# A change to a kernel

A Trainium2 kernel in raw Bass. Each change is traced through the code before it is run; then its result is given, and at the end why.

## The inputs

From the reference program:

~~~python
kernel_name = 'mk_xattn_ffn_d1_seqx_r4_61b588'
~~~

The reference program's inputs, by name, type and shape:

~~~text
x: float32 [4, 1024, 256]
ctx_1024: float32 [4, 77, 256]
fside_Bx16_0: float32 [4, 16]
L0_xattn_ln1_w: float32 [256]
L0_xattn_ln1_b: float32 [256]
L0_xattn_ln2_w: float32 [256]
L0_xattn_ln2_b: float32 [256]
L0_xattn_Wq: float32 [256, 1024]
L0_xattn_Wkv: float32 [256, 2048]
L0_xattn_Wout: float32 [1024, 256]
L0_ffn_Wr: float32 [256, 9]
L0_ffn_Wg: float32 [9, 256, 704]
L0_ffn_Wu: float32 [9, 256, 704]
L0_ffn_Wd: float32 [9, 704, 256]
~~~

## The kernel

This version passes the check below. Parts that the changes do not touch are left out, as marked.

~~~python
from contextlib import ExitStack
import concourse.bass as bass
from concourse import mybir
F32 = mybir.dt.float32
F32R = mybir.dt.float32r
F16 = mybir.dt.float16
I32 = mybir.dt.int32
U32 = mybir.dt.uint32
ALU = mybir.AluOpType
ACT = mybir.ActivationFunctionType
AX_X = mybir.AxisListType.X
P = 128
B, S, D = 4, 1024, 256
M, H, DH = 77, 16, 64
INNER = H * DH
E, FI = 9, 704
KT = D // P
T = B * S // P
TB = S // P
HK = H * M
EX = E + 1
HKE = HK + EX
DE = D + EX
# ... lines 24 to 26 left out
BM = B * M
CR = (BM + P - 1) // P
EPS = 1e-5
QK_SCALE = float(DH) ** -0.5
BATCH_PARTS = [[(max(r * P, b * M) - r * P, min(r * P + P, b * M + M) - r * P, b)
                for b in range(B) if max(r * P, b * M) < min(r * P + P, b * M + M)] for r in range(CR)]
KV_PIECES = [slice(n * INNER + i * INNER // 2, n * INNER + (i + 1) * INNER // 2) for i in range(2) for n in range(2)]
X_PARTS = [(0, TB), (TB, TB + 6), (TB + 6, 2 * TB), (2 * TB, 3 * TB), (3 * TB, T)]
STATS_DONE = 4
VALS_FROM = 4
STORE_HEADS = 4
STORE_BUFFERS = 4
MIX_AT = 4
LATE_VALS = 4
HEADS_IN_BANK = 512 // M
SCORE_BANKS = [(h, min(h + HEADS_IN_BANK, H)) for h in range(0, H, HEADS_IN_BANK)]
PT_GROUPS = [(c, min(c + 4, KC)) for c in range(0, KC, 4)]
NG = len(PT_GROUPS)
W = 256
WB = W // P
REGION = B * S + W
MAX_TILES = B * S // W
EARLY = 3
EARLY_ROWS = EARLY * W
# ... lines 51 to 57 stand in the diff
ROWS = E * REGION + SPARE
GATE, TOKEN = D, D + 1
ROW = D + 2
FC = (FI + P - 1) // P
FHALF = FI - (FC - 1) * P
FULL = (FC - 1) * P
UNITS = FC // 2
GU = 2 * FI
GUCOLS = KT * GU
WCOLS = GUCOLS + FC * D
PIECES = [(n * FI, (n + 1) * FI) for n in range(2 * KT)] + [(GUCOLS, WCOLS - D), (WCOLS - D, WCOLS)]
assert FHALF * 2 == P and len(PIECES) == 2 * UNITS
UNIT_COLS = [[(2 * u * P, min(2 * u + 2, FC) * P), (FI + FHALF + 2 * u * P, min(FI + FHALF + (2 * u + 2) * P, GU))] for u in range(UNITS)]
WEIGHT_SLOTS = 3
TILES = [(WB, n - EARLY) for n in range(EARLY)]
for pair in range(NP):
    TILES.append((WB, pair))
    if pair in SINGLES_AFTER:
        TILES.append((1, SINGLES_AFTER.index(pair)))
NT = len(TILES)
TILE_UNITS = [UNITS if blocks > 1 else 2 for blocks, _ in TILES]
UNITS_TO = [sum(TILE_UNITS[:t]) for t in range(NT + 1)]
SILUS_TO = [sum(UNITS if blocks > 1 else 1 for blocks, _ in TILES[:t]) for t in range(NT + 1)]
BLOCKS_TO = [sum(blocks for blocks, _ in TILES[:t]) for t in range(NT + 1)]
def is_pair(t):
    return TILES[t][0] > 1
# ... lines 84 to 87 left out
def program(nc, x, ctx_rows, fside, ln1_w, ln1_b, ln2_w, ln2_b, wq, wkv, wout, wr, wg, wu, wd, out):
    valmat_dram = nc.dram_tensor("valmat_dram", (B, H, M, DE), F32).ap()
    expert_in = nc.dram_tensor("expert_in", (ROWS, ROW), F32).ap()
    with ExitStack() as ctx:
# ... lines 92 to 95 left out
        banks = ctx.enter_context(nc.psum_tensor("banks", [P, 8, 512], F32))
        bank = [banks[:, i, :] for i in range(8)]
# ... lines 98 to 101 left out
        hid1_lo = sb("hid1_lo", [P, FC, W], F32R, late)
        res1 = sb("res1", [P, WB, D], F32, late)
        late.close()
        xs = sb("xs", [P, T * D])
        wout_from = T * D - PAIRS * DE
# ... lines 107 to 114 left out
        before = sb("before", [P, P], F16)
# ... lines 116 to 163 left out
        zn = [sb(f"zn{i}", [P, D], F32, att) for i in range(2)]
# ... lines 165 to 175 left out
        c_sb = sb("c_sb", [P, CR, D], F32, prep)
        c_t = sb("c_t", [P, KT, BM], F32, prep)
        mix = sb("mix", [P, KT, D], F32, prep)
# ... lines 179 to 182 left out
        wq_head = sb("wq_head", [P, PAIRS, 2, D], F32, prep)
# ... lines 184 to 219 left out
        hid = [[sb("hid0_hi", [P, FC, W], F32R, ffn), sb("hid0_lo", [P, FC, W], F32R, ffn)],
               [sb("hid1_hi", [P, FC, W], F32R, ffn), hid1_lo]]
        res = [sb("res0", [P, WB, D], F32, ffn), res1]
        tok_gate = [sb(f"tok_gate{i}", [P, WB], F32, ffn) for i in range(2)]
# ... lines 224 to 247 left out
        shifted = sb("shifted", [P, NP], F32, tables)
        start_row = sb("start_row", [P, E], F32, tables)
        rows_end = sb("rows_end", [P, E], F32, tables)
        pair_rows = sb("pair_rows", [P, E], F32, tables)
        single_past = past[:].rearrange("p j e -> p (j e)")[:, 0:NS * SEGS].rearrange("p (k s) -> p k s", s=SEGS)
        single_used = single_room[:].rearrange("p (k s) -> p k s", s=SEGS)
        tables.close()
        wgt_lo.append(sb("wgt_lo1", [P, WCOLS], F32R, ffn))
        ffn.close()
        rows_on.close()
        def gate_up_of(w):
            return w[:, 0:GUCOLS].rearrange("p (k f) -> p k f", k=KT)
        def down_of(w):
            return w[:, GUCOLS:].rearrange("p (c n) -> p c n", c=FC)
        def loaded_weights(slot):
            return wgt[:, slot, :] if isinstance(slot, int) else wgt[:, bass.ds(slot, 1), :].rearrange("p a n -> p (a n)")
        def unit_banks(t, u):
            q = (UNITS_TO[t] + u) % 2
            return banks[:, 2 * q:2 * q + 2, :]
        def turned_tokens(t):
            blocks = TILES[t][0]
            return bank[5 - t % 2][:, 0:KT * blocks * P].rearrange("p (k n) -> p k n", k=KT)
        def tokens_t(t, part):
            return tok_t[t % 2][part][:, :, 0:TILES[t][0] * P]
# ... lines 272 to 277 stand in the diff
            return nc.tensor.matmul(to, a[1], b[0], start=False, stop=last)
        x_loaded = [sem(f"x_loaded{i}") for i in range(len(X_PARTS))]
        ctx_loaded = sem("ctx_loaded")
        wkv_loaded = [sem(f"wkv_loaded{i}") for i in range(len(KV_PIECES))]
        wkv_hi_made = sem("wkv_hi_made")
        wkv_split = sem("wkv_split")
        ctx_made = sem("ctx_made")
        wr_loaded = sem("wr_loaded")
        small_turned = sem("small_turned")
        small_made = sem("small_made")
        act_turned = sem("act_turned")
        dve_turned = sem("dve_turned")
        ctx_hi = sem("ctx_hi")
        ctx_split = sem("ctx_split")
        wq_loaded = sem("wq_loaded")
        wout_loaded = sem("wout_loaded")
        wr_cols_hi = sem("wr_cols_hi")
        wr_cols_split = sem("wr_cols_split")
        small_loaded = sem("small_loaded")
        consts_zero = sem("consts_zero")
        consts_made = sem("consts_made")
        ctx_stats = sem("ctx_stats")
        ctx_rstd = sem("ctx_rstd")
        ctx_normed = sem("ctx_normed")
# ... lines 302 to 383 left out
        hid_ready = sem("hid_ready")
        down_done = sem("down_done")
        res_ready = sem("res_ready")
# ... lines 387 to 402 left out
        def weights_loaded(t, gate_up):
            if not is_pair(t):
# ... lines 405 to 409 left out
        def down_split(t):
            return (early_split, UNITS + 2) if t < EARLY else (weights_split, pieces_to(t + 1))
        def tokens_loaded(t):
            return tok_loaded[t % 2], (t // 2 + 1) * 16
        def prep_bank(n):
            return bank[n % 4]
        def mat_bank(m):
            return bank[4 + m % 4 if m < TURN_AT else LAST_BANKS[m - TURN_AT]]
# ... lines 418 to 452 left out
        def _(sp):
# ... lines 454 to 465 left out
            sp.dma_start(wout_sb[:, :, 0:D], wout.rearrange("(c p) n -> p c n", p=P)).then_inc(wout_loaded, 16)
            tokens = x.rearrange("b (t p) d -> p (b t) d", p=P)
            def load_x(i):
                t0, t1 = X_PARTS[i]
                sp.dma_start(xs[:, t0 * D:t1 * D].rearrange("p (t d) -> p t d", d=D),
# ... lines 471 to 486 left out
            def store_sums(t0, t1, stored=sums_stored):
                sp.wait_ge(att_added, t1)
                sp.dma_start(out[t0 * P:t1 * P, :].rearrange("(t p) d -> p t d", p=P),
                             xs[:, t0 * D:t1 * D].rearrange("p (t d) -> p t d", d=D)).then_inc(stored, 16)
# ... lines 491 to 509 left out
            sp.dma_start(out[B * S:, :].rearrange("(a p) d -> p a d", p=P), blank[:, :, 0:D]).then_inc(sums_stored, 16)
# ... lines 511 to 524 left out
            def load_down(e, to, loaded, needed=None):
                rows = wd[bass.ds(e, 1), :, :].rearrange("a f n -> (a f) n")
                to = down_of(to)
                sp.dma_start(to[:, 0:FC - 1, :], rows[0:FULL, :].rearrange("(c p) n -> p c n", p=P), cond=needed).then_inc(loaded, 16)
                for n in range(2):
                    sp.dma_start(to[n * FHALF:(n + 1) * FHALF, FC - 1, :], rows[FULL:FI, :], cond=needed).then_inc(loaded, 16)
            def load_tokens(t):
                blocks, n = TILES[t]
# ... lines 533 to 536 left out
                table = (tile_table if is_pair(t) else single_table)[0:1, 1, n:n + 1]
                row = sp.value_load(table, min_val=0, max_val=ROWS - blocks * P)
                sp.dma_start(tok[t % 2][:, 0:blocks, :], expert_in[bass.ds(row, blocks * P), :].rearrange("(a p) d -> p a d", p=P)
# ... lines 540 to 591 left out
            sp.wait_ge(early_split, UNITS + 2)
            load_single_gate_up(0)
            load_single_down(0)
            def refill_gate_up(t):
                n = TILES[t][1]
                if is_pair(t) and n + WEIGHT_SLOTS < NP:
                    sp.wait_ge(weights_split, pieces_to(t) + 2 * KT)
                    load_pair_gate_up(n + WEIGHT_SLOTS)
                elif not is_pair(t) and n + 1 < NS:
                    sp.wait_ge(weights_split, pieces_to(t) + 2 * KT)
                    load_single_gate_up(n + 1)
            def refill_down(t):
                n = TILES[t][1]
                if is_pair(t) and n + WEIGHT_SLOTS < NP:
                    sp.wait_ge(weights_split, pieces_to(t + 1))
                    load_pair_down(n + WEIGHT_SLOTS)
                elif not is_pair(t) and n + 1 < NS:
                    sp.wait_ge(weights_split, pieces_to(t + 1))
                    load_single_down(n + 1)
            for t in range(EARLY, NT):
                if t + 1 < NT:
# ... lines 613 to 618 left out
            sp.wait_ge(added, BLOCKS_TO[NT] * 16)
        @block.gpsimd
        def _(pool):
# ... lines 622 to 651 left out
            nc.gpsimd.memset(wq_head[:], 1.0 / D).then_inc(halves_filled, 1)
            pool.wait_ge(consts_made, 10)
            X_CHAIN = 13
            def x_variance(b):
# ... lines 656 to 664 left out
                nc.gpsimd.tensor_scalar(var, var, 4.0 / D, None, ALU.mult).then_inc(x_chain, 1)
# ... lines 666 to 698 left out
            def make_rows(t, c):
# ... lines 700 to 703 left out
                nc.gpsimd.tensor_copy(row[:, 1, 0:D], row[:, 0, 0:D]).then_inc(rows_made, 1)
# ... lines 705 to 736 left out
                    scatter(s - 4, c - 4)
                if s == T + 2:
                    for t in range(2):
                        note(t)
                if not behind and has(s, 3):
                    gate_sum(s - 3, c - 3)
                ahead = s // TB + 1
                if ahead < B:
                    if s % TB == STATS_DONE - 1:
                        x_variance(ahead)
                    elif s % TB == STATS_DONE:
                        x_root(ahead, 0)
                    elif s % TB == STATS_DONE + 1:
                        x_root(ahead, 1)
                    elif s % TB == STATS_DONE + 2:
                        x_offset(ahead)
                        x_lacks(ahead)
            def note(t):
                i, blocks = t % 2, TILES[t][0]
                pool.wait_ge(*tokens_loaded(t))
                nc.gpsimd.tensor_copy(tok_gate[i][:, 0:blocks], tok[i][:, 0:blocks, GATE])
                nc.gpsimd.tensor_copy(tok_id[i][:, 0:blocks], tok[i][:, 0:blocks, TOKEN]).then_inc(tok_noted, 1)
            for s in range(T + 4):
# ... lines 760 to 767 stand in the diff
            pool.wait_ge(tail_row_made, 1)
            for e in range(POOL_TAILS):
                store_tail(pool, e, pool_tails_stored)
            pool.wait_ge(tok_noted, 2)
            pool.wait_ge(sums_stored, 16 * (B + 1))
            pool.wait_ge(last_stored, 16)
            for t in range(NT):
                pool.wait_ge(tok_noted, t + 1)
                add_results(t)
                if t + 2 < NT:
                    note(t + 2)
        @block.scalar
        def _(act):
            def empty(n, to, src):
                act.wait_ge(prep_made, n + 1)
                nc.scalar.activation(to, src, ACT.Copy).then_inc(prep_moved, 1)
            def round_kv(pieces):
                for i in pieces:
                    act.wait_ge(wkv_loaded[i], 16)
                    nc.scalar.activation(wkv_hi[:, :, KV_PIECES[i]], wkv_sb[:, :, KV_PIECES[i]], ACT.Copy).then_inc(wkv_hi_made, 1)
            round_kv(range(1))
            act.wait_ge(small_made, 1)
            act.wait_ge(ctx_made, 1)
            nc.scalar.activation(c_t[:, 0, :], prep_bank(0)[:, 0:BM], ACT.Identity,
                                 bias=ln_cols[:, 1, 0:1], scale=ln_cols[:, 0, 0:1]).then_inc(act_turned, 1)
            act.wait_ge(act_turned, 1)
            nc.scalar.activation(c_parts[0][:, 0, :], c_t[:, 0, :], ACT.Copy).then_inc(ctx_hi, 1)
            act.wait_ge(dve_turned, 1)
            nc.scalar.activation(c_parts[0][:, 1, :], c_t[:, 1, :], ACT.Copy).then_inc(ctx_hi, 1)
            round_kv(range(1, len(KV_PIECES)))
            for c in range(PAIRS):
                act.wait_ge(prep_made, PREP_V + c + 1)
                src = prep_bank(PREP_V + c)
                nc.scalar.activation(v_whole[:, :, c, :], src[:, 0:(CR - 1) * P].rearrange("p (r n) -> p r n", n=P), ACT.Copy)
                nc.scalar.activation(v_last[:, c, :], src[:, (CR - 1) * P:BM], ACT.Copy).then_inc(prep_moved, 1)
# ... lines 803 to 806 left out
            for c in range(PAIRS):
                act.wait_ge(prep_made, PREP_WQ + c + 1)
                for i in range(2):
                    rows = slice(i * DH, (i + 1) * DH)
                    nc.scalar.activation(wq_head[rows, c, i, :], prep_bank(PREP_WQ + c)[rows, 0:D], ACT.Copy)
                if not c:
                    nc.scalar.activation(wr_sum[:], prep_bank(PREP_WQ)[:, DE:DE + EX], ACT.Copy)
                nc.scalar.activation(wout_sb[:, c, D:], prep_bank(PREP_WQ + c)[:, D:DE], ACT.Copy).then_inc(prep_moved, 1)
            for k in range(KT):
                ins = nc.scalar.activation(keymat[0][:, :, k * HKE + HK:(k + 1) * HKE],
                                           wr_sb[:, k, :].unsqueeze(1).to_broadcast([P, B, EX]), ACT.Copy)
            ins.then_inc(wr_cols_hi, 1)
            def val_move(m):
# ... lines 820 to 824 left out
                nc.scalar.activation(staging(n)[0:rows, 2 * c:2 * c + 2, :], val_banks(m)[0:rows], ACT.Copy).then_inc(val_moved[0], 1)
            def normed_plus_one(t, i):
                act.wait_ge(x_off_made, t // TB + 1)
                nc.scalar.activation(zn[i][:], xs[:, t * D:(t + 1) * D], ACT.Identity,
                                     bias=x_off[:, t:t + 1], scale=x_rstd[:, t:t + 1]).then_inc(zn_ready, 1)
            def turn_move(s, c):
                act.wait_ge(turn_done, s + 2)
                nc.scalar.activation(zn_t[(c + 1) % 2][0][:], bank[5][:, 0:KT * P].rearrange("p (k n) -> p k n", n=P),
                                     ACT.Copy).then_inc(turn_moved, 1)
            for m in range(MATS):
# ... lines 835 to 841 left out
                nc.scalar.activation(keymat[0][:, :, at:at + M], mat_bank(m)[:, 0:BM].rearrange("p (b k) -> p b k", b=B),
                                     ACT.Copy).then_inc(mat_hi, 1)
                if m == X_OFF_AT:
                    normed_plus_one(0, 0)
            def softmax_exp(t, c, i):
                act.wait_ge(row_min_made, t * len(SCORE_BANKS) + i + 1)
                h0, h1 = SCORE_BANKS[i]
                for h in range(h0, h1):
                    ins = nc.scalar.activation(prob[c % 2][:, h * M:(h + 1) * M], bank[i][:, (h - h0) * M:(h - h0 + 1) * M],
                                               ACT.Exp, bias=row_min[c % 2][:, h:h + 1], scale=-1.0,
                                               accum_out=row_sum[c % 2][:, h:h + 1])
                ins.then_inc(exp_done, 1)
            def val_round(b, g):
                act.wait_ge(valmat_loaded, (b + 1) * VAL_LOAD)
                nc.scalar.activation(val_chunk(valmat_hi, b, g), val_chunk(valmat_f, b, g), ACT.Copy).then_inc(valmat_hi_made, 1)
            def prob_round(t, c, g):
                act.wait_ge(prob_turned, t * NG + (g + 1))
                c0, c1 = PT_GROUPS[g]
                for rows, m0, m1 in turned_chunks(c0, c1):
                    ins = nc.scalar.activation(prob_t[c % 2][0][0:rows, m0:m1, :],
                                               turned_bank(c, g, rows, m0 - c0, m1 - c0), ACT.Copy)
                ins.then_inc(prob_moved, 1)
            def step(s, c):
# ... lines 865 to 867 left out
                if s == T + 1:
                    tok_move(0)
# ... lines 870 to 884 left out
                    softmax_exp(s, c, 2)
                if has(s, 3):
                    act.wait_ge(gap_ready, s - 2)
                    act.wait_ge(y_rstd_made, s - 2)
                    nc.scalar.activation(gap_exp[(c - 3) % 2][:], gap[(c - 3) % 2][:], ACT.Exp, scale=y_rstd[:]).then_inc(gap_exp_done, 1)
                if s == 1:
                    for g in range(len(VAL_CHUNKS)):
                        val_round(0, g)
                if s == T:
                    for u in range(UNITS):
                        early_round(u)
                elif s == T + 1:
                    early_down_round()
                elif s == T + 2:
                    nc.scalar.activation(row_sum[0][:, 0:1], eps[:], ACT.Silu)
            def tok_move(t):
                act.wait_ge(tok_turned, t + 1)
                nc.scalar.activation(tokens_t(t, 0), turned_tokens(t), ACT.Copy).then_inc(tok_moved, 1)
            def weights_of(t):
                if not is_pair(t):
                    return spare_wgt[:]
                n = TILES[t][1]
                return loaded_weights(act.value_load(tile_table[0:1, 2, n:n + 1], min_val=0, max_val=WEIGHT_SLOTS - 1) if n else 0)
            def round_pieces(t, u, src):
                act.wait_ge(*weights_loaded(t, u < UNITS - 1))
                if u == UNITS - 1 and t > EARLY:
                    act.wait_ge(down_done, t - 1)
                for p0, p1 in PIECES[2 * u:2 * u + 2]:
                    nc.scalar.activation(wgt_hi[half_of(t)][:, p0:p1], src[:, p0:p1], ACT.Copy).then_inc(weights_hi, 1)
            def early_round(u):
                if not u:
                    act.wait_ge(early_gu_loaded, WEIGHT_LOADS)
                hi, src = (gate_up_of(w) for w in (wgt_hi[0], spare_wgt))
                for c0, c1 in UNIT_COLS[u]:
                    ins = nc.scalar.activation(hi[:, :, c0:c1], src[:, :, c0:c1], ACT.Copy)
                ins.then_inc(early_hi, 1)
            def early_down_round():
                act.wait_ge(early_d_loaded, WEIGHT_LOADS)
                for p0, p1 in PIECES[2 * KT:]:
                    nc.scalar.activation(wgt_hi[0][:, p0:p1], spare_wgt[:, p0:p1], ACT.Copy).then_inc(early_hi, 1)
            def silu(t, u):
                q = (UNITS_TO[t] + u) % 2
                act.wait_ge(gu_done, UNITS_TO[t] + u + 1)
                if u < UNITS - 1:
                    nc.scalar.activation(gate_act[q][:], unit_banks(t, u)[:, :, 0:W], ACT.Silu).then_inc(silu_done, 1)
                else:
                    nc.scalar.activation(gate_act[q][:, 0, :], unit_banks(t, u)[:, 0, 0:W], ACT.Silu)
                    nc.scalar.activation(gate_act[q][FHALF:P, 1, :], unit_banks(t, u)[0:FHALF, 1, 0:W], ACT.Silu).then_inc(silu_done, 1)
            def single_silu(t):
                act.wait_ge(gu_done, UNITS_TO[t] + 1)
                nc.scalar.activation(single_act[:], unit_banks(t, 0).rearrange("p b n -> p (b n)")[:, 0:FI], ACT.Silu).then_inc(silu_done, 1)
            def hid_round(t, u):
                q, i = (UNITS_TO[t] + u) % 2, t % 2
                act.wait_ge(hid_made, UNITS_TO[t] + u + 1)
                if u < UNITS - 1:
                    nc.scalar.activation(hid[i][0][:, 2 * u:2 * u + 2, :], hid_f[q][:], ACT.Copy).then_inc(hid_hi, 1)
                else:
                    nc.scalar.activation(hid[i][0][:, FC - 2, :], hid_f[q][:, 0, :], ACT.Copy)
                    nc.scalar.activation(hid[i][0][0:FHALF, FC - 1, :], hid_f[q][0:FHALF, 1, :], ACT.Copy).then_inc(hid_hi, 1)
            def single_hid_round(t):
                i, singles = t % 2, TILES[t][1]
                whole, fifth, half = turned_hid(t)
                act.wait_ge(hid_turned, singles * 2 + 1)
                nc.scalar.activation(hid[i][0][:, 0:FC - 2, 0:P], whole, ACT.Copy).then_inc(hid_hi, 1)
                act.wait_ge(hid_turned, singles * 2 + 2)
                nc.scalar.activation(hid[i][0][:, FC - 2, 0:P], fifth, ACT.Copy)
# ... lines 951 to 973 stand in the diff
            def single_step(t):
                last = t == NT - 1
                src = None if last else weights_of(t + 1)
                single_silu(t)
                if not last:
                    round_pieces(t + 1, 0, src)
                    tok_move(t + 1)
                    round_pieces(t + 1, 1, src)
                res_move(t - 1)
                single_hid_round(t)
                if not last:
                    round_pieces(t + 1, 2, src)
            for s in range(T + 4):
                step(s, s)
            tok_move(1)
            for t in range(NT):
                if t == EARLY:
                    act.wait_ge(fresh_ready, 1)
                    act.wait_ge(pads_zeroed, 1)
                    act.wait_ge(sums_stored, 16 * (B + 1))
                if is_pair(t):
                    pair_step(t)
                else:
                    single_step(t)
            res_move(NT - 1)
        @block.tensor
        def _(pe):
# ... lines 1001 to 1006 left out
            nc.tensor.transpose(bank[2][:, 0:4 * KT], ln_rows[:], ident[0:4 * KT, 0:4 * KT])
            nc.tensor.matmul(bank[2][:, P:P + B * H], ones[0:1, :], side_row[:], start=True, stop=True).then_inc(small_turned, 1)
            pe.wait_ge(ctx_normed, 1)
            for k in range(KT):
                for r in range(CR):
                    rows = context_rows(r)
                    mm = nc.tensor.transpose(bank[k][:, r * P:r * P + rows], c_sb[0:rows, r, k * P:(k + 1) * P],
                                             ident[0:rows, 0:rows])
                mm.then_inc(ctx_made, 1)
            pe.wait_ge(ctx_split, KT)
            def turned_kv(to, c):
                for k in range(KT):
                    mm = product(to[:, 0:BM], [w[:, k, c * P:(c + 1) * P] for w in (wkv_hi, wkv_lo)],
                                 [x[:, k, :] for x in c_parts], k == 0, k == KT - 1)
                return mm
            for c in range(PAIRS):
# ... lines 1023 to 1025 left out
                turned_kv(bank[4 + c % 4], c).then_inc(keys_made, 1)
# ... lines 1027 to 1029 left out
            for n in range(4):
                to = fill(PREP_OUT + n)
                for c in range(4):
                    at = n % 2 * 4 + c
                    mm = nc.tensor.transpose(to[:, c * P:(c + 1) * P], wout_sb[:, at, n // 2 * P:(n // 2 + 1) * P], ident[:])
                mm.then_inc(prep_made, 1)
# ... lines 1036 to 1038 left out
            for c in range(PAIRS):
                to = fill(PREP_WQ + c)
                for k in range(KT):
                    nc.tensor.matmul(to[:, 0:D], wq_sb[:, k, c * P:(c + 1) * P], mix[:, k, :],
# ... lines 1043 to 1047 left out
                for k in range(KT):
                    mm = nc.tensor.matmul(to[:, D:DE], wout_t[:, k, c * P:(c + 1) * P], wr_sb[:, k, :],
                                          start=k == 0, stop=k == KT - 1)
                mm.then_inc(prep_made, 1)
            pe.wait_ge(keys_moved, PAIRS)
            def val(m):
# ... lines 1054 to 1061 left out
                for i in range(2):
                    half = slice(i * DH, (i + 1) * DH)
                    mm = nc.tensor.matmul(val_banks(m)[0:rows, i, :], v_t[r][half, c, :], wout_sb[half, c, :],
                                          start=True, stop=True)
                mm.then_inc(val_made, 1)
            def turn(s, c):
# ... lines 1068 to 1071 left out
                for k in range(KT):
                    mm = nc.tensor.transpose(bank[5][:, k * P:(k + 1) * P], zn[(c + 1) % 2][:, k * P:(k + 1) * P], ident[:])
                mm.then_inc(turn_done, 1)
# ... lines 1075 to 1087 left out
            def scores(s, c, i):
                h0, h1 = SCORE_BANKS[i]
                cols = (h1 - h0) * M + (EX if h1 == H else 0)
                for k in range(KT):
                    at = k * HKE + h0 * M
                    mm = product(bank[i][:, 0:cols], [z[:, k, :] for z in zn_t[c % 2]],
                                 [z[:, s // TB, at:at + cols] for z in keymat], k == 0, k == KT - 1)
                return mm
            def turn_probs(t, c, g):
# ... lines 1097 to 1099 left out
                for m in range(c0, c1):
                    n = P if m < KC - 1 else KLAST
                    mm = nc.tensor.transpose(bank[3 + (c * NG + g) % 2][0:n, (m - c0) * P:(m - c0 + 1) * P],
                                             prob[c % 2][:, m * P:m * P + n], ident[:])
                mm.then_inc(prob_turned, 1)
            def tok_turn(t):
                i, blocks = t % 2, TILES[t][0]
                pe.wait_ge(*tokens_loaded(t))
                if t > 1:
                    pe.wait_ge(tok_split, t - 1)
                    if not is_pair(t - 2):
                        pe.wait_ge(hid_ready, UNITS_TO[t - 1])
                for k in range(KT):
                    for a in range(blocks):
                        mm = nc.tensor.transpose(turned_tokens(t)[:, k, a * P:(a + 1) * P], tok[i][:, a, k * P:(k + 1) * P], ident[:])
                mm.then_inc(tok_turned, 1)
            def unit_free(t, u):
                n = UNITS_TO[t] + u
# ... lines 1118 to 1121 left out
                if u == 1 and t and not is_pair(t - 1):
                    pe.wait_ge(hid_ready, n - 2)
            def gate_up(t, u):
# ... lines 1125 to 1129 left out
                for f in range(2 * u, 2 * u + 2):
                    starts = [(0, f * P), (W, FI + FHALF + f * P)] if f < FC - 1 else [(0, FULL)]
                    for at, col in starts:
                        for k in range(KT):
                            mm = product(unit_banks(t, u)[:, f % 2, at:at + W], [x[:, k, col:col + P] for x in w],
                                         [x[:, k, :] for x in tok_t[i]], k == 0, k == KT - 1)
                mm.then_inc(gu_done, 1)
            def attend(t, c, g):
                pe.wait_ge(prob_split, t * NG + (g + 1))
                half = t // TB % 2
                for m in range(*PT_GROUPS[g]):
                    n = P if m < KC - 1 else KLAST
                    mm = product(bank[6][:, 0:DE], [p[0:n, m, :] for p in prob_t[c % 2]],
                                 [v[0:n, half, m, :] for v in (valmat_hi, valmat_lo)], m == 0, m == KC - 1)
                return mm
            def step(s, c):
# ... lines 1146 to 1170 left out
                if has(s, 2):
                    if c > 2:
                        pe.wait_ge(att_added, s - 2)
                    for g in range(NG):
                        if (s - 2) % TB == 0:
                            pe.wait_ge(valmat_split, (s - 2) // TB * len(VAL_CHUNKS) + 2 + g)
                        mm = attend(s - 2, c - 2, g)
                    mm.then_inc(att_done, 1)
                for m in late_vals(s):
                    val(m)
                if s == T:
                    tok_turn(0)
                if has(s, 3):
                    pe.wait_ge(picks_ready, s - 2)
                    nc.tensor.matmul(bank[7][:, 16:16 + E], before[:], picks[:], start=True, stop=False)
                    mm = nc.tensor.matmul(bank[7][:, 16:16 + E], ones_h[:], picks_sum[:], start=False, stop=True)
                    if s - 3 == T - 1:
                        nc.tensor.matmul(bank[7][:, 32:32 + E], ones_h[:], picks[:], start=True, stop=False)
                        mm = nc.tensor.matmul(bank[7][:, 32:32 + E], ones_h[:], picks_sum[:], start=False, stop=True)
                    mm.then_inc(ranks_done, 1)
                if s == T + 1:
                    gate_up(0, 1)
                    tok_turn(1)
            for s in range(T + 4):
                step(s, s)
            def single_gate_up(t):
                i = t % 2
                pe.wait_ge(*gate_up_split(t, 0))
                pe.wait_ge(tok_split, t + 1)
                w = [gate_up_of(x) for x in (wgt_hi[i], wgt_lo[i])]
                for n in range(3):
                    if n != 1:
                        unit_free(t, n // 2)
                    cols = slice(n * 512, min(n * 512 + 512, GU))
                    to = unit_banks(t, n // 2)[:, n % 2, 0:cols.stop - cols.start]
                    for k in range(KT):
                        mm = product(to, [tokens_t(t, part)[:, k, :] for part in range(2)], [x[:, k, cols] for x in w], k == 0, k == KT - 1)
                    if n:
                        mm.then_inc(gu_done, 1)
            def hid_turn(t):
                whole, fifth, half = turned_hid(t)
                pe.wait_ge(hid_made, UNITS_TO[t] + 2)
                for c in range(FC - 2):
                    mm = nc.tensor.transpose(whole[:, c, :], single_hid[:, c * P:(c + 1) * P], ident[:])
                mm.then_inc(hid_turned, 1)
                nc.tensor.transpose(fifth, single_hid[:, FULL - P:FULL], ident[:])
                nc.tensor.transpose(half, single_hid[:, FULL:FI], ident[:]).then_inc(hid_turned, 1)
# ... lines 1218 to 1245 stand in the diff
                if t + 1 < NT:
                    tok_turn(t + 1)
                down(t - 1)
                hid_turn(t)
            for t in range(NT):
                if is_pair(t):
                    pair_step(t)
                else:
                    single_step(t)
            down(NT - 1)
        @block.vector
        def _(dve):
            def settle():
                dve.drain()
            nc.vector.memset(c_mv[:], 1.0)
            dve.wait_ge(ctx_loaded, 32)
            for r in range(CR):
                rows = context_rows(r)
                nc.vector.bn_stats(c_stats[0:rows, r, :], c_sb[0:rows, r, :])
            settle()
            for r in range(CR):
                rows = context_rows(r)
                nc.vector.bn_aggr(c_mv[0:rows, r, :], c_stats[0:rows, r, :])
# ... lines 1269 to 1271 left out
            nc.vector.tensor_copy(ln_cols[:].rearrange("p i k -> p (i k)"), bank[2][:, 0:4 * KT])
            nc.vector.tensor_copy(side[:].rearrange("p b h -> p (b h)"), bank[2][:, P:P + B * H]).then_inc(small_made, 1)
            dve.wait_ge(ctx_rstd, 1)
            for r in range(CR):
                rows = context_rows(r)
                ins = nc.vector.tensor_scalar(c_sb[0:rows, r, :], c_sb[0:rows, r, :], c_mv[0:rows, r, 0:1], c_rstd[0:rows, r:r + 1],
                                              ALU.subtract, ALU.mult)
            ins.then_inc(ctx_normed, 1)
# ... lines 1280 to 1300 left out
            nc.vector.tensor_scalar(q_mix[:], q_mix[:], 1.0 / D, None, ALU.mult)
            settle()
            def mix_queries():
                for k in range(KT):
                    nc.vector.tensor_scalar(mix[:, k, :], blank[:, 0, 0:D], q_mix[:, k:k + 1], None, ALU.add)
                settle()
                for k in range(KT):
                    ins = nc.vector.tensor_scalar(mix[:, k, k * P:(k + 1) * P], ident[:], ln_cols[:, 2, k:k + 1], q_mix[:, k:k + 1],
                                                  ALU.mult, ALU.add)
                ins.then_inc(mix_made, 1)
            for c in range(PAIRS):
# ... lines 1312 to 1314 left out
                for i in range(2):
                    own = slice(i * DH, (i + 1) * DH)
                    other = slice((1 - i) * DH, (2 - i) * DH)
                    keys = bank[4 + c % 4][own, 0:BM].rearrange("p (b k) -> p b k", b=B)
                    for rows, by in ((own, side_scale), (other, side_shift)):
                        ins = nc.vector.tensor_tensor(k_head[rows, c, i, :].rearrange("p (b k) -> p b k", b=B), keys,
                                                      by[own, :, 2 * c + i].unsqueeze(2).to_broadcast([DH, B, M]), ALU.mult)
                ins.then_inc(keys_moved, 1)
# ... lines 1323 to 1329 left out
            def token_stats(t0, t1):
                for t in range(t0, t1):
                    dve.wait_ge(x_loaded[next(i for i, part in enumerate(X_PARTS) if t < part[1])], 16)
                    ins = nc.vector.bn_stats(x_stats[:, t, :], xs[:, t * D:(t + 1) * D])
                if t1 % TB == 0:
                    ins.then_inc(x_counted, 1)
# ... lines 1336 to 1351 left out
            def zn_rest(s, c):
                dve.wait_ge(turn_moved, s + 2)
                to = zn_t[(c + 1) % 2]
                nc.vector.tensor_tensor(to[1][:], bank[5][:, 0:KT * P].rearrange("p (k n) -> p k n", n=P), to[0][:].bitcast(F32),
                                        ALU.subtract).then_inc(zn_split, 1)
            for m in range(X_OFF_AT, MATS):
                if m == X_OFF_AT:
                    dve.wait_ge(wr_cols_hi, 1)
                    for k in range(KT):
                        hi, lo = (z[:, :, k * HKE + HK:(k + 1) * HKE] for z in keymat)
                        ins = nc.vector.tensor_tensor(lo, wr_sb[:, k, :].unsqueeze(1).to_broadcast([P, B, EX]), hi.bitcast(F32),
                                                      ALU.subtract)
                    ins.then_inc(wr_cols_split, 1)
# ... lines 1365 to 1371 left out
            def prob_rest(t, c, g):
                c0, c1 = PT_GROUPS[g]
                dve.wait_ge(prob_moved, t * NG + (g + 1))
                for rows, m0, m1 in turned_chunks(c0, c1):
                    hi, lo = (p[0:rows, m0:m1, :] for p in prob_t[c % 2])
                    ins = nc.vector.tensor_tensor(lo, turned_bank(c, g, rows, m0 - c0, m1 - c0), hi.bitcast(F32), ALU.subtract)
                ins.then_inc(prob_split, 1)
            def add_attention(t):
                dve.wait_ge(att_done, t + 1)
                row = xs[:, bass.ds(t * D, D)]
                nc.vector.tensor_tensor(row, row, bank[6][:, 0:D], ALU.add)
# ... lines 1383 to 1386 left out
            def normalise(t, c):
# ... lines 1388 to 1390 left out
                nc.vector.tensor_scalar(xn[c % 4][:, 0, 0:D], xs[:, bass.ds(t * D, D)], y_mv[:, 0:1], y_rstd[:],
                                        ALU.subtract, ALU.mult).then_inc(xn_ready, 1)
            def softmax_min(t, c, i):
                h0, h1 = SCORE_BANKS[i]
                dve.wait_ge(scores_done, t * len(SCORE_BANKS) + (i + 1))
                nc.vector.tensor_reduce(row_min[c % 2][:, h0:h1], bank[i][:, 0:(h1 - h0) * M].rearrange("p (h k) -> p h k", k=M),
                                        AX_X, ALU.min).then_inc(row_min_made, 1)
            def own_logits(t, c):
# ... lines 1399 to 1402 left out
                nc.vector.scalar_tensor_tensor(out=x_logits[c % 4][:], in0=bank[len(SCORE_BANKS) - 1][:, at:at + E],
# ... lines 1404 to 1407 left out
            def all_logits(t, c):
# ... lines 1409 to 1412 left out
                nc.vector.tensor_tensor(logits[:], bank[6][:, D:D + E], centre[:], ALU.subtract).then_inc(att_added, 1)
# ... lines 1414 to 1425 left out
            def find_most():
                dve.wait_ge(ranks_done, EARLY_SEEN + 1)
                nc.vector.tensor_tensor(seen[0:1, :], bank[7][0:1, 16:16 + E], region_start[0:1, :], ALU.subtract)
# ... lines 1429 to 1434 left out
            def allot(t, c):
                dve.wait_ge(ranks_done, t + 1)
                nc.vector.tensor_tensor(picked[:], pick[:], bank[7][:, 16:16 + E].unsqueeze(1).to_broadcast([P, 2, E]), ALU.mult)
# ... lines 1438 to 1497 left out
            def table_counts():
                nc.vector.tensor_copy(next_row[:], bank[7][:, 32:32 + E])
# ... lines 1500 to 1591 left out
            def zero_pads(i):
                return nc.vector.memset(down_of(wgt_lo[i])[FHALF:P, FC - 1, :].bitcast(U32), 0)
            def early_rest(u):
                dve.wait_ge(early_hi, u + 1)
                hi, lo, src = (gate_up_of(w) for w in (wgt_hi[0], wgt_lo[0], spare_wgt))
                for c0, c1 in UNIT_COLS[u]:
                    ins = nc.vector.tensor_tensor(lo[:, :, c0:c1], src[:, :, c0:c1], hi[:, :, c0:c1].bitcast(F32), ALU.subtract)
                ins.then_inc(early_split, 1)
            def early_down_rest():
                zero_pads(0)
                for n, (p0, p1) in enumerate(PIECES[2 * KT:]):
                    rows = FHALF if n else P
                    dve.wait_ge(early_hi, UNITS + n + 1)
# ... lines 1605 to 1609 left out
            def weights_of(t):
                if not is_pair(t):
# ... lines 1612 to 1622 left out
            def hidden(t, u):
                q = (UNITS_TO[t] + u) % 2
                dve.wait_ge(silu_done, SILUS_TO[t] + u + 1)
                if u < UNITS - 1:
# ... lines 1627 to 1631 left out
            def single_hidden(t):
# ... lines 1633 to 1639 left out
                dve.wait_ge(gu_done, UNITS_TO[t] + 2)
                nc.vector.tensor_tensor(single_hid[:, f:FULL], single_act[:, f:FULL], unit_banks(t, 1)[:, 0, 0:FULL - f], ALU.mult
                                        ).then_inc(hid_made, 1)
            def hid_rest(t, u):
                q = (UNITS_TO[t] + u) % 2
                dve.wait_ge(hid_hi, UNITS_TO[t] + u + 1)
                hi, lo = hid[t % 2]
                if u < UNITS - 1:
                    nc.vector.tensor_tensor(lo[:, 2 * u:2 * u + 2, :], hid_f[q][:], hi[:, 2 * u:2 * u + 2, :].bitcast(F32), ALU.subtract
                                            ).then_inc(hid_ready, 1)
                else:
                    nc.vector.tensor_tensor(lo[:, FC - 2, :], hid_f[q][:, 0, :], hi[:, FC - 2, :].bitcast(F32), ALU.subtract)
                    nc.vector.tensor_tensor(hi[FHALF:P, FC - 1, :], hid_f[q][0:FHALF, 1, :], hi[0:FHALF, FC - 1, :].bitcast(F32),
                                            ALU.subtract).then_inc(hid_ready, 1)
            def single_hid_rest(t):
                hi, lo = hid[t % 2]
                whole, fifth, half = turned_hid(t)
                dve.wait_ge(hid_hi, UNITS_TO[t] + 1)
                nc.vector.tensor_tensor(lo[:, 0:FC - 2, 0:P], whole, hi[:, 0:FC - 2, 0:P].bitcast(F32), ALU.subtract).then_inc(hid_ready, 1)
                dve.wait_ge(hid_hi, UNITS_TO[t] + 2)
                nc.vector.tensor_tensor(lo[:, FC - 2, 0:P], fifth, hi[:, FC - 2, 0:P].bitcast(F32), ALU.subtract)
                nc.vector.tensor_tensor(hi[FHALF:P, FC - 1, 0:P], half, hi[0:FHALF, FC - 1, 0:P].bitcast(F32), ALU.subtract
                                        ).then_inc(hid_ready, 1)
            def pair_step(t):
# ... lines 1664 to 1672 stand in the diff
                last = t == NT - 1
                src = None if last else weights_of(t + 1)
                single_hidden(t)
                if not last:
                    rest_pieces(t + 1, 0, src)
                    tok_rest(t + 1)
                    rest_pieces(t + 1, 1, src)
                single_hid_rest(t)
                if not last:
                    rest_pieces(t + 1, 2, src)
            dve.wait_ge(consts_made, 10)
            nc.vector.memset(most[:], 0.0)
            for s in range(T + 4):
                step(s, s)
            table_counts()
            hidden(0, 0)
            tok_rest(1)
            table_tiles()
            hidden(0, 1)
            hid_rest(0, 0)
            table_experts()
            hidden(0, 2)
            hid_rest(0, 1)
            table_rows()
            hid_rest(0, 2)
# ... lines 1698 to 1700 left out
            hid_rest(1, 0)
            table_slots()
            hidden(1, 1)
            hid_rest(1, 1)
# ... lines 1705 to 1707 left out
            hid_rest(1, 2)
# ... lines 1709 to 1711 left out
            for t in range(EARLY - 1, NT):
                if is_pair(t):
# ... lines 1714 to 1718 left out
def kernel(**inputs):
# ... lines 1720 to 1728 left out
    args.append(nc.dram_tensor("result", (B * S + W, D), F32, kind="ExternalOutput").ap())
    program(nc, *args)
    r = run_bass_kernel_spmd(nc, [arrays], core_ids=[0])
    return r.results[0]["result"][:B * S].reshape(B, S, D)
~~~

## The check

Each version is built for the chip and then run in the instruction-level simulator with its race detector on. The run must end, and the outputs must be finite and agree with the reference within bounds. A version can fail by a data race, a semaphore race, a deadlock, NaN or inf, wrong values, a read of memory that it has not written, or a refusal by the build. The simulator fills memory that was never written with NaN and refuses most reads of bytes that still belong to an earlier tile.

## Change 1, to the kernel above

~~~diff
--- before.py
+++ after.py
@@ -51,7 +51,7 @@
 EARLY_SEEN = 27
 NP = 2 * B * S // W - EARLY
 NS = 8
-SINGLES_AFTER = (2, 6, 10, 13, 17, 21, 24, 28)
+SINGLES_AFTER = (2, 5, 9, 12, 16, 19, 23, 26)
 SEGS = 2 * E
 assert EARLY_SEEN * 2 * P >= E * EARLY_ROWS
 SPARE = 5 * W
@@ -272,6 +272,10 @@
         def turned_hid(t):
             return (unit_banks(t, 1)[:, 1, :].rearrange("p (c n) -> p c n", n=P), bank[5 - t % 2][:, KT * P:KT * P + P],
                     bank[5 - t % 2][0:FHALF, KT * P + P:KT * P + 2 * P])
+        def result_bank(t, a):
+            if t == NT - 1 and a:
+                return bank[7 - t % 2][:, 0:D]
+            return bank[6 + t % 2][:, a * D:(a + 1) * D]
         def product(to, a, b, first, last):
             nc.tensor.matmul(to, a[0], b[0], start=first, stop=False)
             nc.tensor.matmul(to, a[0], b[1], start=False, stop=False)
@@ -760,8 +764,8 @@
                 step(s, s)
             def add_results(t):
                 i = t % 2
-                pool.wait_ge(res_ready, t + 1)
                 for a in range(TILES[t][0]):
+                    pool.wait_ge(res_ready, BLOCKS_TO[t] + a + 1)
                     nc.gpsimd.indirect_dma_start(out, bass.IndirectOffsetOnAxis(ap=tok_id[i][:, a:a + 1], axis=0),
                                                  res[i][:, a, :], None, compute_op=ALU.add).then_inc(added, 16)
                 pool.wait_ge(added, BLOCKS_TO[t + 1] * 16)
@@ -951,23 +955,28 @@
                 nc.scalar.activation(hid[i][0][0:FHALF, FC - 1, 0:P], half, ACT.Copy).then_inc(hid_hi, 1)
             def res_move(t):
                 i = t % 2
-                act.wait_ge(down_done, t + 1)
                 act.wait_ge(tok_noted, t + 1)
                 if t > 1:
                     act.wait_ge(added, BLOCKS_TO[t - 1] * 16)
                 for a in range(TILES[t][0]):
-                    ins = nc.scalar.activation(res[i][:, a, :], bank[6 + i][:, a * D:(a + 1) * D], ACT.Copy, scale=tok_gate[i][:, a:a + 1])
-                ins.then_inc(res_ready, 1)
+                    act.wait_ge(down_done, t + 1 + (a if t == NT - 1 else 0))
+                    nc.scalar.activation(res[i][:, a, :], result_bank(t, a), ACT.Copy, scale=tok_gate[i][:, a:a + 1]
+                                         ).then_inc(res_ready, 1)
             def pair_step(t):
                 ahead = EARLY - 1 <= t < NT - 1
                 src = weights_of(t + 1) if ahead else None
                 for u in range(UNITS):
                     silu(t, u)
+                    soon = u == UNITS - 1 and (t == NT - 1 or not is_pair(t + 1))
+                    if soon:
+                        hid_round(t, u)
                     if ahead:
                         round_pieces(t + 1, u, src)
-                    hid_round(t, u)
+                    if not soon:
+                        hid_round(t, u)
                     if u == UNITS - 2 and t:
-                        tok_move(t + 1)
+                        if t < NT - 1:
+                            tok_move(t + 1)
                         if t == 2:
                             act.wait_ge(last_stored, 16)
                         res_move(t - 1)
@@ -1218,28 +1227,43 @@
             def down(t):
                 i, blocks = t % 2, TILES[t][0]
                 pe.wait_ge(*down_split(t))
-                pe.wait_ge(hid_ready, UNITS_TO[t + 1])
+                pe.wait_ge(hid_ready, UNITS_TO[t + 1] - (t == NT - 1))
                 if t > 1:
-                    pe.wait_ge(res_ready, t - 1)
+                    pe.wait_ge(res_ready, BLOCKS_TO[t - 1])
                 elif t:
                     pe.wait_ge(tail_row_made, 1)
                     pe.wait_ge(slot_ready, T)
                 else:
                     pe.wait_ge(att_added, T)
                 w = [down_of(x[half_of(t)]) for x in (wgt_hi, wgt_lo)]
+                to = [result_bank(t, a) for a in range(blocks)]
+                h = [[x[:, :, a * P:(a + 1) * P] for x in hid[i]] for a in range(blocks)]
+                def inner(a, f0, f1):
+                    for f in range(f0, f1):
+                        product(to[a], [x[:, f, :] for x in h[a]], [x[:, f, :] for x in w], f == 0, False)
+                def last_inner(a):
+                    for x in w:
+                        mm = nc.tensor.matmul(to[a], h[a][0][:, FC - 1, :], x[:, FC - 1, :], start=False, stop=x is w[1])
+                    return mm
+                if t == NT - 1:
+                    inner(0, 0, FC - 2)
+                    pe.wait_ge(res_ready, BLOCKS_TO[t])
+                    inner(1, 0, FC - 2)
+                    pe.wait_ge(hid_ready, UNITS_TO[t + 1])
+                    for a in range(blocks):
+                        inner(a, FC - 2, FC - 1)
+                        last_inner(a).then_inc(down_done, 1)
+                    return
                 for a in range(blocks):
-                    to = bank[6 + i][:, a * D:(a + 1) * D]
-                    h = [x[:, :, a * P:(a + 1) * P] for x in hid[i]]
-                    for f in range(FC - 1):
-                        product(to, [x[:, f, :] for x in h], [x[:, f, :] for x in w], f == 0, False)
-                    for x in w:
-                        mm = nc.tensor.matmul(to, h[0][:, FC - 1, :], x[:, FC - 1, :], start=False, stop=x is w[1])
+                    inner(a, 0, FC - 1)
+                    mm = last_inner(a)
                 mm.then_inc(down_done, 1)
             def pair_step(t):
                 for u in range(0 if t else UNITS - 1, UNITS):
                     gate_up(t, u)
                     if u == UNITS - 2:
-                        tok_turn(t + 1)
+                        if t < NT - 1:
+                            tok_turn(t + 1)
                         down(t - 1)
             def single_step(t):
                 single_gate_up(t)
@@ -1664,9 +1688,13 @@
                 src = weights_of(t + 1) if t < NT - 1 else None
                 for u in range(UNITS):
                     hidden(t, u)
+                    soon = u == UNITS - 1 and (t == NT - 1 or not is_pair(t + 1))
+                    if soon:
+                        hid_rest(t, u)
                     if t < NT - 1:
                         rest_pieces(t + 1, u, src)
-                    hid_rest(t, u)
+                    if not soon:
+                        hid_rest(t, u)
                     if t < NT - 1 and u == UNITS - 2:
                         tok_rest(t + 1)
             def single_step(t):
~~~

### Trace

1. Hunks in diff order.
 - `SINGLES_AFTER` changes, which changes `TILES`, `UNITS_TO`, `SILUS_TO` and `BLOCKS_TO`.
 - `result_bank` is new. It gives banks 6/7, and for block 1 of the last tile the other of the two.
 - `add_results` waits on `res_ready` per block.
 - `res_move` waits on `down_done` per block in the last tile and increments `res_ready` per block.
 - Scalar `pair_step` moves `hid_round` ahead of `round_pieces` when `soon`, and skips `tok_move` in the last tile.
 - `down` waits on `res_ready` in blocks, and has a split last tile with two `down_done` increments.
 - Tensor `pair_step` skips `tok_turn` in the last tile.
 - Vector `pair_step` moves `hid_rest` when `soon`.

2. The tile list. NP = 2*4096/256 - 3 = 29, NS = 8, NT = 40. Early tiles are t=0..2. Singles now stand at t = 6, 10, 15, 19, 24, 28, 33, 37; formerly at 6, 11, 16, 20, 25, 30, 34, 39. All eight values lie below 29, so all eight singles and 29 pairs remain and BLOCKS_TO[40] is unchanged at 72. SP's final `added` total therefore holds. The last tile, t=39, is pair 28, and t=38 is pair 27.

3. Do the moved singles meet a bank pairing that was never formed before? Unit banks depend on the parity of UNITS_TO, which is the number of pairs before the tile. Turned banks depend on t%2. Old combinations (t parity, unit parity) include (0,0), (1,0), (0,1), (1,1). New: t=6 (0,0), t=10 (0,1), t=15 (1,1), t=19 (1,0), then the same four repeat. The smallest run of pairs between singles is still three. Every wait involved is computed from the tables, for example `pe.wait_ge(hid_ready, UNITS_TO[t - 1])` in `tok_turn`. No new combination appears.

4. Single weights. `load_single_gate_up(n + 1)` waits for the split of single n, and no reload follows n=7. Pair 28 is loaded at pair 25 (t=35). Both waits use `pieces_to(t)`. The lines of `weights_loaded`, `pieces_to` and SP's loop body at 613-618 are left out. The printed refill code is indexed by n and t only, so a shift of positions does not alter what it promises.

5. Units of `res_ready`. `res_move` now increments once per block, and `BLOCKS_TO[t]` counts the blocks before tile t.
 - Pool: tile 6 (single) waits 12+0+1 = 13. Tile 39 waits 70+1 and 70+2. Scalar moves tiles in order, so value 71 means block 0 of tile 39.
 - Tensor: `down(t)` waits `BLOCKS_TO[t - 1]`, which is all blocks of tiles 0..t-2, the last user of bank 6+t%2. At t=2 that is 2 blocks, tile 0. At t=39 it is BLOCKS_TO[38], which covers tile 37, the last user of bank 7.
 Printed consumers all moved to the new unit. A single engine raises it, so no other increment can meet a wait early.

6. `added` in the new per-block form. Both scatters of a tile share the semaphore, and the Trainium skill's DMA page warns that a partial count across two DMAs in flight says nothing. Pool waits `BLOCKS_TO[t + 1] * 16` after each tile before issuing more. Scalar's `added` wait, `BLOCKS_TO[t - 1] * 16`, is a total at a tile boundary. The counts cannot mix. Two blocks of one pair were already in flight together.

7. Is `tok_gate[i]` overwritten too soon? `note(t + 2)` follows `add_results(t)`, which has waited for both `res_ready` increments of t, so both activations that read `tok_gate` are complete. `res[i]` is rewritten only after `added` covers tile t-2. Closed.

8. Last tile, tensor. `down(39)` has i=1, so `result_bank(39,0)` = bank[7][:, 0:256] and `result_bank(39,1)` = bank[7-1] = bank[6][:, 0:256]. FC=6 and UNITS=3. `hid_ready` at UNITS_TO[40]-1 means units 0 and 1, so f=0..3 are complete in hi and lo. `inner(0, 0, 4)` reads exactly f=0..3. Scalar and Vector may then be writing columns FC-2 and FC-1, that is f=4 and 5, which are disjoint bytes. Before f=4 and 5 there is `pe.wait_ge(hid_ready, UNITS_TO[t + 1])`.

9. Does bank 6 collide with tile 38's evacuation? `down(38)` fills bank 6, and `res_move(38)` reads it in two activations. `pe.wait_ge(res_ready, BLOCKS_TO[t])` with t=39 is 70, reached only by the second of them. `inner(1, ...)` stands after that wait. While Scalar reads bank 6, tensor writes only bank 7.

10. Accumulation flags. The groups of block 0 and block 1 are open together. The PSUM page says a start clears the bits of its whole bank and quadrants; here the groups lie in banks 7 and 6, so neither clears the other. `f == 0` starts each once, and the later `inner(a, 4, 5)` and `last_inner` carry start=False. For other tiles the blocks share a bank but run one after the other, block 0 being finished before block 1 starts.

11. `down_done` in the last tile: 39 tiles before, then 40 after block 0 and 41 after block 1. `res_move(39)` waits 40+a. After 40, Scalar reads bank 7 while tensor writes bank 6: separate banks. For t<39 the wait is t+1 for both blocks. Other printed waits, `act.wait_ge(down_done, t - 1)`, reach at most 38, so the extra count meets nobody early.

12. Can the last tile deadlock? Tensor at 39: gate_up 0, gate_up 1, `down(38)`, gate_up 2, `down(39)`. Scalar: silu and hid_round of units 0 and 1, then `res_move(38)`, needing down_done 39, tok_noted 39 (after add_results(36)) and added through tile 36. Tensor's `down(38)` needs hid_ready of tile 38 and res_ready through tile 36, both earlier. Then Scalar does silu(39,2) and hid_round, and Vector's hid_rest gives the final hid_ready. `res_move(39)` needs tok_noted 40, after add_results(37). No cycle. Skipping `tok_turn(40)` and `tok_move(40)` goes together, and Vector's `tok_rest` already had `t < NT - 1`.

13. `soon`, for t=5: Scalar runs silu(5,2), hid_round(5,2), round_pieces(6,2); Vector runs hidden, hid_rest, rest_pieces(6,2). Both engines reverse the same pair, so hid_made→hid_hi→hid_ready comes first, then weights_hi→split. `round_pieces(6,2)` waits down_done 5, that is `down(4)`, which tensor issues before gate_up(5,2). No cycle.

14. Does the earlier `hid_round` write hid while an old `down` reads it? It overwrites hid[t%2], last read by `down(t-2)`. `res_move(t-2)`, run by Scalar in tile t-1, waited down_done t-1, which covers it. If t-1 is single, `single_step` calls `res_move(t-2)` likewise before. The hid_f and gate_act reuse waits come from the same hid_made and hid_hi chain, only sooner.

15. Names and operands. `to`, `h`, `w` are bound before `inner` is called; `x is w[1]` compares list members. Activation reads PSUM and writes SBUF; matmul output is 256 columns in one bank. Legal.

16. Nothing found stands as a fault. The riskiest new access is block 1 of tile 39 in bank 6, closed by `pe.wait_ge(res_ready, BLOCKS_TO[t])`. Remaining doubt lies in left-out waits, such as SP's loop and any unseen reader of `res_ready`. The forecast is a pass.

Verdict before the run: it passes the check (chance of passing: 87 in 100).

### Result

The version passed the check. It also gave the right result on a Trainium2 chip.

## Why change 1 passed

A near version failed with a data race:

~~~text
PsumBankConflict: PSUM bank conflict (core 0): Activation READ(banks) and the earlier PE WRITE(banks) both use PSUM bank 6, partitions 0-31, and nothing orders them: the earlier instruction is PE instruction #2380 and engine Activation is only synchronized with PE instructions through #2363.
Prior Instruction I-13377 :  PE Matmult out=[dt.float32@banks_set+3328:[[4096, 128], [1, 256]]] in=[dt.float32r@wgt_lo0_set+4096:[[4352, 128], [1, 256]], dt.float32r@hid0_hi_set+1408:[[1536, 128], [1, 128]]] start_tensor_calc=False stop_tensor_calc=True tile_size=(128, 128) tile_position=(0, 0)  update:S[down_done]++1
[cut]
~~~

From that version to this one (the hunks that bear on the fault; 6 others are left out):

~~~diff
--- before.py
+++ after.py
@@ -273,4 +273,8 @@
             return (unit_banks(t, 1)[:, 1, :].rearrange("p (c n) -> p c n", n=P), bank[5 - t % 2][:, KT * P:KT * P + P],
                     bank[5 - t % 2][0:FHALF, KT * P + P:KT * P + 2 * P])
+        def result_bank(t, a):
+            if t == NT - 1 and a:
+                return bank[7 - t % 2][:, 0:D]
+            return bank[6 + t % 2][:, a * D:(a + 1) * D]
         def product(to, a, b, first, last):
             nc.tensor.matmul(to, a[0], b[0], start=first, stop=False)
@@ -956,6 +960,6 @@
                     act.wait_ge(added, BLOCKS_TO[t - 1] * 16)
                 for a in range(TILES[t][0]):
-                    act.wait_ge(down_done, BLOCKS_TO[t] + a + 1)
-                    nc.scalar.activation(res[i][:, a, :], bank[6 + i][:, a * D:(a + 1) * D], ACT.Copy, scale=tok_gate[i][:, a:a + 1]
+                    act.wait_ge(down_done, t + 1 + (a if t == NT - 1 else 0))
+                    nc.scalar.activation(res[i][:, a, :], result_bank(t, a), ACT.Copy, scale=tok_gate[i][:, a:a + 1]
                                          ).then_inc(res_ready, 1)
             def pair_step(t):
@@ -1232,17 +1237,32 @@
                     pe.wait_ge(att_added, T)
                 w = [down_of(x[half_of(t)]) for x in (wgt_hi, wgt_lo)]
+                to = [result_bank(t, a) for a in range(blocks)]
+                h = [[x[:, :, a * P:(a + 1) * P] for x in hid[i]] for a in range(blocks)]
+                def inner(a, f0, f1):
+                    for f in range(f0, f1):
+                        product(to[a], [x[:, f, :] for x in h[a]], [x[:, f, :] for x in w], f == 0, False)
+                def last_inner(a):
+                    for x in w:
+                        mm = nc.tensor.matmul(to[a], h[a][0][:, FC - 1, :], x[:, FC - 1, :], start=False, stop=x is w[1])
+                    return mm
+                if t == NT - 1:
+                    inner(0, 0, FC - 2)
+                    pe.wait_ge(res_ready, BLOCKS_TO[t])
+                    inner(1, 0, FC - 2)
+                    pe.wait_ge(hid_ready, UNITS_TO[t + 1])
+                    for a in range(blocks):
+                        inner(a, FC - 2, FC - 1)
+                        last_inner(a).then_inc(down_done, 1)
+                    return
                 for a in range(blocks):
-                    to = bank[6 + i][:, a * D:(a + 1) * D]
-                    h = [x[:, :, a * P:(a + 1) * P] for x in hid[i]]
-                    for f in range(FC - 1):
-                        product(to, [x[:, f, :] for x in h], [x[:, f, :] for x in w], f == 0, False)
-                    for x in w:
-                        mm = nc.tensor.matmul(to, h[0][:, FC - 1, :], x[:, FC - 1, :], start=False, stop=x is w[1])
-                    mm.then_inc(down_done, 1)
+                    inner(a, 0, FC - 1)
+                    mm = last_inner(a)
+                mm.then_inc(down_done, 1)
             def pair_step(t):
                 for u in range(0 if t else UNITS - 1, UNITS):
                     gate_up(t, u)
                     if u == UNITS - 2:
-                        tok_turn(t + 1)
+                        if t < NT - 1:
+                            tok_turn(t + 1)
                         down(t - 1)
             def single_step(t):
~~~

Both blocks of an ordinary tile share one bank through `bank[6 + t % 2][:, a * D:(a + 1) * D]`, so Scalar must not read block 0 while the PE still writes block 1. In this version `mm.then_inc(down_done, 1)` stands after the block loop, and `act.wait_ge(down_done, t + 1 + (a if t == NT - 1 else 0))` asks for the whole tile. Only the last tile signals per block, and there `result_bank` puts the blocks in banks 7 and 6.

The near version raised `down_done` inside the loop and waited `BLOCKS_TO[t] + a + 1` with both blocks in one bank. The message fits. Offset 3328 is 6*512 + 256, block 1 in bank 6. The operand offset 1408 in `hid0_hi` is 5*256 + 128, the last chunk of block 1. A block takes 5*3 + 2 = 17 matmuls, and 2380 - 2363 = 17, so Scalar was synchronised only through the end of block 0. The reader is likely the block 0 activation of `res_move`; its id is cut.

The deciding rule comes from the PSUM skill page and the message: two engines conflict by bank and quadrant, even on disjoint columns. The first kernel was protected by its single increment and single wait per tile.

The trace in hindsight. The forecast was right. Steps 8, 9 and 11 decided it: block 1 of tile 39 in bank 6, `pe.wait_ge(res_ready, BLOCKS_TO[t])` at 70, and `down_done` 40 then 41 with the blocks in separate banks, while for t < 39 both blocks wait t + 1. What the near version lacked is the whole-tile increment and wait of step 11. Its message names `hid0_hi` and bank 6, hence an even tile and not tile 39. Steps 8 and 9 cover the split of the last tile, which the near version did not have.

One sentence of the trace is false, without harm to the verdict. Step 9 says that tensor writes only bank 7 while Scalar reads bank 6, but `gate_up(39, 2)` stands between `down(38)` and `down(39)` and writes unit banks 2 and 3. It does not touch bank 6, so the step's conclusion holds.

Recounted: NT 40, 72 blocks, singles at 6, 10, 15, 19, 24, 28, 33, 37. Step 4 rested partly on the left-out lines of SP's loop, `weights_loaded` and `pieces_to`. Step 14 did so for the reuse of `hid_f` and `gate_act`, whose `hidden` body is left out. The passing run settles these doubts, and step 16's about SP's loop and unseen `res_ready` readers, for the checker; the chip result was also right.

To carry over. When a completion signal is split from per tile to per block so that another engine can start early, check that the block read and the block still being written lie in different PSUM banks or quadrants; disjoint columns of one bank and quadrant are not enough.
